# A change to a kernel

A Trainium2 kernel in raw Bass. Each change is traced through the code before it is run; then its result is given, and at the end why.

## The inputs

From the reference program:

~~~python
kernel_name = 'mk_decoder_postln_d2_seqx_r4_229e72'
~~~

The reference program's inputs, by name, type and shape:

~~~text
x: float32 [4, 512, 256]
ctx_1024: float32 [4, 1601, 256]
fside_1xSxS2_0: float32 [1, 512, 1601]
mask_BxS2_if1: int32 [4, 1601]
L0_attn_theta_K: float32 [256, 256]
L0_attn_theta_V: float32 [256, 256]
L0_attn_theta_Q: float32 [256, 256]
L0_attn_W0: float32 [256, 256]
L0_attn_b0: float32 [256]
L0_xattn_W1: float32 [256, 256]
L0_xattn_b1: float32 [256]
L0_xattn_W2: float32 [256, 256]
L0_xattn_b2: float32 [256]
L0_ffn_Wr: float32 [256, 8]
L0_ffn_br: float32 [8]
L0_ffn_Wi: float32 [8, 256, 1024]
L0_ffn_bi: float32 [8, 1024]
L0_ffn_Wg: float32 [8, 256, 1024]
L0_ffn_bg: float32 [8, 1024]
L0_ffn_Wo: float32 [8, 1024, 256]
L0_ffn_bo: float32 [8, 256]
L0_ffn_gamma: float32 [8, 256]
L0_ffn_beta: float32 [8, 256]
L1_attn_w_qkv: float32 [768, 256]
L1_attn_w_out: float32 [256, 256]
L1_xattn_Wq: float32 [256, 256]
L1_xattn_bq: float32 [256]
L1_xattn_Wk: float32 [256, 256]
L1_xattn_bk: float32 [256]
L1_xattn_Wv: float32 [256, 256]
L1_xattn_bv: float32 [256]
L1_xattn_Wo: float32 [256, 256]
L1_xattn_bo: float32 [256]
L1_ffn_ln_gamma: float32 [256]
L1_ffn_ln_beta: float32 [256]
L1_ffn_fc1_q: int32 [256, 1024]
L1_ffn_fc1_scales: float32 [2, 1024]
L1_ffn_fc1_bias: float32 [1024]
L1_ffn_fc2_q: int32 [1024, 256]
L1_ffn_fc2_scales: float32 [8, 256]
L1_ffn_fc2_bias: float32 [256]
~~~

## The kernel

This version passes the check below. Parts that the changes do not touch are left out, as marked.

~~~python
import math
from contextlib import ExitStack
import numpy as np
import concourse.bass as bass
from concourse import mybir
P = 128
B, S, D = 4, 512, 256
T = B * S
NT = T // P
KD = D // P
TPB = S // P
S2 = 1601
NK2 = (S2 + P - 1) // P
F = 1024
NF = F // P
E = 8
H, DH = 16, 16
LN_EPS = 1e-5
F32 = mybir.dt.float32
F16 = mybir.dt.float16
BF16 = mybir.dt.bfloat16
I32 = mybir.dt.int32
ALU = mybir.AluOpType
ACT = mybir.ActivationFunctionType
# ... lines 25 to 35 stand in the diff
        self.neg_half = sb("neg_half", [P, NT])
        self.half_ready = sem("half_ready")
        self.stats_ready = sem("stats_ready")
        self.mv_ready = sem("mv_ready")
        self.ve_ready = sem("ve_ready")
        self.rstd_ready = sem("rstd_ready")
        self.normed = sem("normed")
# ... lines 43 to 45 left out
    def statistics(self, dve, c, sum_ready, first=0, per=1):
        for t in range(c * TPB, (c + 1) * TPB):
            dve.wait_ge(sum_ready, first + t // per + 1)
            self.nc.vector.bn_stats(self.stats_buf[:, t, :], self.X[:, t, :]).then_inc(self.stats_ready, 1)
        for t in range(c * TPB, (c + 1) * TPB):
            dve.wait_ge(self.stats_ready, t + 1)
            self.nc.vector.bn_aggr(self.mv[:, t, :], self.stats_buf[:, t, :]).then_inc(self.mv_ready, 1)
    def statistics_of(self, dve, t, sum_ready):
        dve.wait_ge(sum_ready, t + 1)
        self.nc.vector.bn_stats(self.stats_buf[:, t, :], self.X[:, t, :]).then_inc(self.stats_ready, 1)
        dve.wait_ge(self.stats_ready, t + 1)
        self.nc.vector.bn_aggr(self.mv[:, t, :], self.stats_buf[:, t, :]).then_inc(self.mv_ready, 1)
    def inverse_deviation(self, pool, c, tiles=None):
# ... lines 59 to 61 left out
        self.nc.gpsimd.tensor_scalar(self.var_eps[:, g], self.mv[:, g, 1], self.eps, 1.0,
# ... lines 63 to 72 left out
    def normalize_of(self, dve, t):
        self.nc.vector.tensor_scalar(self.X[:, t, :], self.X[:, t, :], self.mv[:, t, 0:1], self.rstd[:, t:t + 1],
                                     ALU.subtract, ALU.mult).then_inc(self.normed, 1)
    def normalize(self, dve, c, out=None):
        out = self.X if out is None else out
        dve.wait_ge(self.rstd_ready, c + 1)
        for t in range(c * TPB, (c + 1) * TPB):
            self.nc.vector.tensor_scalar(out[:, t, :], self.X[:, t, :], self.mv[:, t, 0:1], self.rstd[:, t:t + 1],
                                         ALU.subtract, ALU.mult).then_inc(self.normed, 1)
# ... lines 82 to 89 left out
        nc.tensor.matmul(bank, ident, x, start=True, stop=True)
# ... lines 91 to 105 left out
def phase_ttt(nc, ctx, dram, X, XT, ident, early):
    sb = lambda n, s, dt=F32: ctx.enter_context(nc.sbuf_tensor(f"A_{n}", s, dt))
# ... lines 108 to 125 left out
    norm = Norm(ctx, nc, "A_norm", X, LN_EPS)
# ... lines 127 to 157 left out
    def four(m):
        return masks[:, m * HB:(m + 1) * HB].rearrange("p (a c) -> p a c", a=1).broadcast_to([P, TPB, HB])
# ... lines 160 to 163 left out
    with nc.Block() as block:
# ... lines 165 to 359 left out
        def _(pool):
            norm.setup(pool)
            pool.wait_ge(small_loaded, 32)
            tt = nc.gpsimd.tensor_tensor
            nc.gpsimd.memset(YI[:].rearrange("p b s -> p (b s)"), 0.0).then_inc(cleared, 1)
            def start(b):
                pool.wait_ge(packed, 2 * (b + 1))
                for q, m in enumerate((LEVELS - 1, 0)):
                    x = view(XY[:, b, q, :])
                    tt(x, view(G64[:, b, :]), four(m), ALU.mult).then_inc(start_tmp, 1)
                    pool.wait_ge(start_tmp, 2 * b + q + 1)
                    tt(x, x, four(LEVELS), ALU.add).then_inc(start_ready, 1)
            for b in range(B - 1):
                start(b)
            for n in range(small_steps):
# ... lines 375 to 379 left out
                tt(view(CT[:, n % 4, :]), view(G64[:, b, :]), four(m), ALU.mult).then_inc(mask_ready, 1)
# ... lines 381 to 392 left out
        def _(dve):
# ... lines 394 to 442 left out
            def finished(b):
                dve.wait_ge(sum_ready, NT - B + b + 1)
                for t in range(b * TPB, (b + 1) * TPB):
                    nc.vector.bn_stats(norm.stats_buf[:, t, :], X[:, t, :]).then_inc(norm.stats_ready, 1)
                for t in range(b * TPB, (b + 1) * TPB):
                    dve.wait_ge(norm.stats_ready, t + 1)
                    nc.vector.bn_aggr(norm.mv[:, t, :], norm.stats_buf[:, t, :]).then_inc(norm.mv_ready, 1)
# ... lines 450 to 468 left out
SLOTS = 256
HALVES = SLOTS // P
TILES = (2 * T + E * (SLOTS - 1)) // SLOTS
# ... lines 472 to 474 left out
WCOL = 3 * KD * F
PIECES = 4
PIECE = WCOL // PIECES
W_SLOTS = 3
# ... lines 479 to 507 left out
class Early:
    def __init__(self, ctx, nc, dram):
        self.nc, self.dram = nc, dram
        sb = lambda n, s, dt=F32: ctx.enter_context(nc.sbuf_tensor(f"early_{n}", s, dt))
        sem = lambda n: ctx.enter_context(nc.semaphore(f"early_{n}"))
        self.G, self.g = sb("G", [P, KD, D]), sb("g", [P, KD])
        self.ctxT, self.bias, self.more = sb("ctxT", [P, 2, S2]), sb("bias", [P, S2]), sb("more", [P, 2, S2])
        self.more_loaded = [sem(f"more_loaded{i}") for i in range(2)]
        self.T_parts, self.q_parts = sb("T_parts", [P, 2, KD, S2], F16), sb("q_parts", [P, 2, KD, S], F16)
        self.T_high, self.T_low, self.asked, self.q_high, self.q_low = (sem(n) for n in ("T_high", "T_low", "asked", "q_high", "q_low"))
        self.w_loaded, self.ctx_loaded, self.bias_loaded = sem("w_loaded"), sem("ctx_loaded"), sem("bias_loaded")
        self.product, self.copied, self.bias_scaled = sem("product"), sem("copied"), sem("bias_scaled")
        self.loaded, self.scaled, self.high, self.low, self.stored = (sem(f"split_{n}") for n in ("loaded", "scaled", "high", "low", "stored"))
# ... lines 521 to 524 left out
        self.parts = free[:, 1, 0:PIECE].bitcast(F16).rearrange("p (a w) -> p a w", a=2)
    def sync(self, sp):
        dram = self.dram
# ... lines 528 to 533 left out
        sp.dma_start(self.bias[:], dram["fside"][0:P]).then_inc(self.bias_loaded, 16)
# ... lines 535 to 551 left out
    def store(self, sp, n):
        e, q = divmod(n, PIECES)
        sp.dma_start(self.dram["w_split"][e, :, :, q * PIECE:(q + 1) * PIECE], self.parts).then_inc(self.stored, 16)
# ... lines 555 to 582 left out
    def context_low(self, dve, k):
        dve.wait_ge(self.T_high, k + 1)
        self.nc.vector.scalar_tensor_tensor(self.T_parts[:, 1, k, :], self.ctxT[:, k, :], C_SCALE, self.T_parts[:, 0, k, :],
                                            ALU.mult, ALU.subtract).then_inc(self.T_low, 1)
# ... lines 587 to 592 left out
    def queries_high(self, act, banks):
        for m in range(KD):
            act.wait_ge(self.asked, m + 1)
            self.nc.scalar.activation(self.q_parts[:, 0, m, :], banks[m][:], ACT.Identity, bias=self.g[:, m:m + 1]).then_inc(self.q_high, 1)
    def queries_low(self, dve, banks):
        for m in range(KD):
            dve.wait_ge(self.q_high, m + 1)
            self.nc.vector.scalar_tensor_tensor(self.q_parts[:, 1, m, :], banks[m][:], self.g[:, m:m + 1], self.q_parts[:, 0, m, :],
                                                ALU.add, ALU.subtract).then_inc(self.q_low, 1)
    def scale_bias(self, pool):
        pool.wait_ge(self.bias_loaded, 16)
        self.nc.gpsimd.tensor_scalar(self.bias[:], self.bias[:], S_SCALE, 0.0, ALU.mult, ALU.add).then_inc(self.bias_scaled, 1)
# ... lines 605 to 617 left out
class Route:
    def __init__(self, ctx, nc, dram, XT):
        self.nc, self.dram, self.XT = nc, dram, XT
        sb = lambda n, s, dt=F32: ctx.enter_context(nc.sbuf_tensor(f"route_{n}", s, dt, side="right"))
        sem = lambda n: ctx.enter_context(nc.semaphore(f"route_{n}"))
        self.Wr, self.br, self.lanes = sb("Wr", [P, KD, E]), sb("br", [P, E]), sb("lanes", [P, E])
        self.logits, self.index8 = sb("logits", [P, 2, TPB, E]), sb("index8", [P, TPB, 8], mybir.dt.uint32)
        self.top8, self.index_f = sb("top8", [P, NT, 8]), sb("index_f", [P, NT, 2])
        self.loaded, self.x_stored = sem("loaded"), sem("x_stored")
        self.routed, self.logits_ready, self.top_ready = sem("routed"), sem("logits_ready"), sem("top_ready")
        self.index_ready, self.index_known = sem("index_ready"), sem("index_known")
# ... lines 629 to 655 left out
class Pieces:
    def __init__(self):
        self.jobs = [("T", 0, 0), ("T", 0, 1), ("N", 0, 0), ("N", 0, 1), ("N", 0, 2)]
        self.first = len(self.jobs)
        self.at_tile = []
        w = SPLIT_FROM
        for n in range(NT):
            b, t = divmod(n, TPB)
            mine = []
            for i in range(2 - n % 2):
                mine.append(("W", w))
                w += 1
            if b + 1 < B:
                mine += ([("T", b + 1, 0), ("T", b + 1, 1)], [("N", b + 1, 0)], [("N", b + 1, 1), ("N", b + 1, 2)], [])[t]
            self.at_tile.append(mine)
            self.jobs += mine
        assert w == E * PIECES
        self.index = {job: j for j, job in enumerate(self.jobs)}
# ... lines 674 to 680 left out
def phase_cross0(nc, ctx, dram, X, XT, ident, early, route):
    sb = lambda n, s, dt=F32: ctx.enter_context(nc.sbuf_tensor(f"B_{n}", s, dt))
# ... lines 683 to 686 left out
    bias = sb("bias", [P, TPB - 1, S2])
# ... lines 688 to 696 left out
    norm = Norm(ctx, nc, "B_norm", X, LN_EPS)
# ... lines 698 to 740 left out
        return [pieces.index[job] for job in pieces.at_tile[n] if job[0] == "W"]
# ... lines 742 to 750 left out
    with nc.Block() as block:
        @block.sync
        def _(sp):
# ... lines 754 to 773 left out
            def store_halves(b):
                for c in range(S2 // KEY_CHUNK):
                    c0, w = chunk_at(c)
# ... lines 777 to 1094 left out
class Carried:
    def __init__(self, ctx, nc, dram):
        self.dram = dram
        self.y_rows = nc.dram_tensor("y_rows", (PAIRS * P + COLS * P, D), F32, kind="Internal").ap()
        self.scattered = [ctx.enter_context(nc.semaphore(f"carried_scattered{i}")) for i in range(N_SLOTS)]
        self.w_loaded = ctx.enter_context(nc.semaphore("carried_w_loaded"))
    def place(self, ctx, nc):
        sb = lambda n, s, dt=F32: ctx.enter_context(nc.sbuf_tensor(f"carried_{n}", s, dt, side="right"))
# ... lines 1103 to 1111 left out
def phase_moe(nc, ctx, held, dram, X, XT, ident, gathered, carried, route):
    sb = lambda n, s, dt=F32: ctx.enter_context(nc.sbuf_tensor(f"C_{n}", s, dt))
# ... lines 1114 to 1122 left out
    bias = sb("bias", [P, E, 2 * NF])
# ... lines 1124 to 1126 left out
    upto, before = sb("upto", [P, E * NT]), sb("before", [P, E * NT])
# ... lines 1128 to 1139 left out
    W = sb("W", [P, W_SLOTS, 2, WCOL], F16)
# ... lines 1141 to 1146 left out
    stats, mv, ve, rstd = sb("stats", [P, 2, 6]), sb("mv", [P, 2, 2]), sb("ve", [P, 2]), sb("rstd", [P, 2])
    neg_half, eps, fence = sb("neg_half", [P, 1]), sb("eps", [P, 1]), sb("fence", [P, 1])
# ... lines 1149 to 1168 left out
    with nc.Block(no_gpsimd_drain=True) as block:
# ... lines 1170 to 1189 left out
        def _(pe):
# ... lines 1191 to 1214 left out
            def first(s, j):
# ... lines 1216 to 1221 left out
                for i in range(2):
                    parts = [(k, a, x) for k in range(KD) for a, x in ((0, x_high), (0, x_low), (1, x_high))]
# ... lines 1224 to 1305 left out
        def _(pool):
            g = nc.gpsimd
            g.memset(neg_half[:], -0.5).then_inc(const_ready, 1)
            g.memset(eps[:], 1e-12).then_inc(const_ready, 1)
# ... lines 1310 to 1329 left out
            def finish(s, q):
                n = s * HALVES + q
                pool.wait_ge(mv_ready, n + 1)
                g.tensor_tensor(ve[:, q:q + 1], mv[:, q, 1:2], eps[:], ALU.add).then_inc(ve_ready, 1)
# ... lines 1334 to 1354 left out
        def _(dve):
# ... lines 1356 to 1396 left out
            v.tensor_scalar(bias[:, :, NF:], bias[:, :, NF:], 0.5, None, ALU.mult).then_inc(bias_ready, 1)
# ... lines 1398 to 1438 left out
            v.tensor_tensor(share[:, 1, :], top8[:, :, 1], top8[:, :, 0], ALU.subtract).then_inc(difference_ready, 1)
# ... lines 1440 to 1445 left out
            def rest_x(s):
                dve.wait_ge(x_high_ready, s + 1)
                v.tensor_tensor(x_low[:, s % 2], xT_ps[:], x_high[:, s % 2], ALU.subtract).then_inc(x_low_ready, 1)
# ... lines 1449 to 1454 left out
            def rest_h(s, q):
                pair = s * NF // 2 + q
                dve.wait_ge(h_high_ready, pair + 1)
                v.tensor_tensor(h_low[:, s % 2, 2 * q:2 * q + 2, :], h[:, pair % 2], h_high[:, s % 2, 2 * q:2 * q + 2, :],
                                ALU.subtract).then_inc(h_low_ready, 1)
            def residual(s, q):
# ... lines 1461 to 1465 left out
                v.bn_stats(stats[:, q, :], R[:, s % 2, q, :]).then_inc(stats_ready, 1)
                dve.wait_ge(stats_ready, n + 1)
                v.memset(fence[:], 0.0)
                v.bn_aggr(mv[:, q, :], stats[:, q, :]).then_inc(mv_ready, 1)
            def scale(s, q):
# ... lines 1471 to 1475 left out
                v.tensor_scalar(o, R[:, s % 2, q, :], mv[:, q, 0:1], rstd[:, q:q + 1], ALU.subtract, ALU.mult).then_inc(n_ready, 1)
# ... lines 1477 to 1503 left out
PARTS = 2
# ... lines 1505 to 1514 left out
SPLIT_SLOTS = 4
class HeadPlaces:
    def __init__(self, ctx, nc, name, n_keys, extra, causal, qd, kd, mask_rows, consts, loaded, early, stored):
        self.loaded, self.early, self.stored = loaded, early, stored
        slots = len(loaded)
        self.qd, self.kd, self.mask_rows, self.consts, self.slots, self.causal = qd, kd, mask_rows, consts, slots, causal
        self.R = STACK + extra
        sb = lambda n, s, dt=F32: ctx.enter_context(nc.sbuf_tensor(f"{name}_{n}", s, dt))
        self.KS, self.QS = sb("KS", [P, slots, 2, n_keys], F16), sb("QS", [P, slots, 2, S], F16)
        self.chunks = (n_keys + S - 1) // S
        self.maxima = sb("maxima", [P, 2, 2, STRIPS // 2 * TPB, self.chunks])
        self.top = sb("top", [P, 2, STRIPS // 2 * TPB])
        self.neg_parts = sb("neg_parts", [P, 2, 2, STRIPS // 2 * TPB], F16)
        self.neg_rows = sb("neg_rows", [STRIPS * 2 * TPB, 2, P], F16)
        self.inv = sb("inv", [P, TPB, STRIPS])
        self.consts_loaded = ctx.enter_context(nc.semaphore(f"{name}_consts_loaded"))
        self.loads = 16 * (8 if causal else 10)
# ... lines 1532 to 1549 left out
class Heads:
    def __init__(self, ctx, nc, name, n_keys, places, V, ATT, idents, tri, ahead, behind, order, start=None):
        self.nc, self.n_keys, self.causal, self.start = nc, n_keys, places.causal, start
        self.places, self.KS, self.QS, self.slots, self.R = places, places.KS, places.QS, places.slots, places.R
        self.V, self.ATT, self.tri, self.ahead, self.behind = V, ATT, tri, ahead, behind
        self.ident, self.ident_half, self.ident_score = idents
        self.tiles = [(kt, min(P, n_keys - kt * P)) for kt in range((n_keys + P - 1) // P)]
        self.L = len(self.tiles)
        self.chunks = places.chunks
        self.cw = -(-n_keys // self.chunks)
        assert (self.chunks - 1) * (self.cw - 1) + self.cw == n_keys or self.chunks == 1
        self.n_max = 2 * TPB * self.chunks
        self.n_scores = STRIPS * self.L
        self.n_ops = self.n_scores // 3 * 2 + 1
        assert self.n_scores % 3 == 1
        self.order = order.split()
        held = lambda kinds: sum(kind in kinds for kind in self.order)
        assert (held("SB"), held("MB"), held("V"), held("R"), held("T")) == (self.n_ops, self.n_max, self.L, 1, 1)
        self.turns = 2 if 2 * self.n_scores <= 36 else 1
        self.ring = 18
        sb = lambda n, s, dt=F32: ctx.enter_context(nc.sbuf_tensor(f"{name}_{n}", s, dt))
        ps = lambda n, s, dt=F32: ctx.enter_context(nc.psum_tensor(f"{name}_{n}", s, dt))
        sem = lambda n: ctx.enter_context(nc.semaphore(f"{name}_{n}"))
        self.probs = sb("probs", [P, self.turns * self.ring, S])
        self.maxima, self.top, self.neg_parts, self.neg_rows, self.inv = places.maxima, places.top, places.neg_parts, places.neg_rows, places.inv
        self.av = sb("av", [P, S])
        self.pair_ps, self.single_ps = ps("pair", [P, 2, S]), ps("single", [P, S])
        self.max_ps = [ps(f"max{i}", [P, 2, S]) for i in range(2)]
        self.av_ps = ps("av_ps", [P, S])
        self.av_cleared = sem("av_cleared")
        self.rows_loaded = [sem(f"rows_loaded{i}") for i in range(self.slots)]
        self.filled, self.read = sem("filled"), sem("read")
        self.top_ready, self.high_ready, self.neg_ready = sem("top_ready"), sem("high_ready"), sem("neg_ready")
        self.scored, self.exp_done, self.valued = sem("scored"), sem("exp_done"), sem("valued")
        self.av_copied, self.inv_ready = sem("av_copied"), sem("inv_ready")
        self.row_loads = 16 * 2
# ... lines 1586 to 1699 left out
    def score_bank(self, i):
        return self.single_ps if i % 3 == 2 else self.pair_ps[:, i % 3, :]
# ... lines 1702 to 1737 left out
    def tensor(self, pe):
        pe.wait_ge(self.places.consts_loaded, 64)
        n = 0
        for kind, k in self.walk():
# ... lines 1742 to 1758 left out
            if kind == "T":
                if k == GROUPS - 2 and self.start is not None:
# ... lines 1761 to 1768 left out
    def exponentials(self, act, s):
        g, i, w = self.op_parts(s)
        act.wait_ge(self.scored, s + 1)
        before = self.tiles_before(g, i + w - 1)
# ... lines 1773 to 1775 left out
        src = self.single_ps[:] if i % 3 == 2 else self.pair_ps[:, 0:w, :]
# ... lines 1777 to 1791 left out
    def negate(self, dve, n, g):
# ... lines 1793 to 1799 left out
        v.tensor_scalar(self.neg_parts[:, :, 0], top, -1.0 / SCORE, None, ALU.mult).then_inc(self.high_ready, 1)
        dve.wait_ge(self.high_ready, g + 1)
        v.scalar_tensor_tensor(self.neg_parts[:, :, 1], top, -1.0 / SCORE, self.neg_parts[:, :, 0],
                               ALU.mult, ALU.subtract).then_inc(self.neg_ready, 1)
# ... lines 1804 to 1808 left out
    def divide(self, dve, n, g):
# ... lines 1810 to 1814 left out
        v.tensor_tensor(self.ATT[:, :, g * STRIPS * DH:(g + 1) * STRIPS * DH].rearrange("p t (u d) -> p t u d", d=DH), token[:, :, :, 0:DH],
                        self.inv[:].rearrange("p t (u a) -> p t u a", a=1).broadcast_to([P, TPB, STRIPS, DH]), ALU.mult).then_inc(self.read, 1)
    def vector(self, dve):
        self.nc.vector.memset(self.av_ps[:], 0.0).then_inc(self.av_cleared, 1)
        n = 0
        for kind, k in self.walk():
# ... lines 1821 to 1823 left out
                self.copy_rows(dve, n, k)
            if kind == "X":
                self.start.vector(dve, START_ITEMS[k])
            if kind == "T":
# ... lines 1828 to 1841 stand in the diff
            self.shift_ready, self.bias_ready, self.based = sem("shift_ready"), sem("bias_ready"), sem("based")
            self.need = 48
    def make_banks(self, ctx):
        self.turn_ps = [ctx.enter_context(self.nc.psum_tensor(f"{self.name}_turn{i}", [P, S], F32)) for i in range(KD)]
        self.out_ps = [ctx.enter_context(self.nc.psum_tensor(f"{self.name}_out{i}", [P, 2, D], F32)) for i in range(2)]
    def sync(self, sp):
        sp.dma_start(self.W[:], self.WoT.rearrange("(k p) d -> p k d", p=P)).then_inc(self.loaded, 16)
        if self.bias is not None:
            bo, bv = self.bias
# ... lines 1851 to 1855 left out
    def attended_half(self, pe, c, h):
        if c >= 1:
            pe.wait_ge(self.copied, KD * (c - 1) + h + 1)
        for t in range(TPB):
            last = self.nc.tensor.transpose(self.turn_ps[h][:, t * P:(t + 1) * P], self.ATT[:, t, c * D + h * P:c * D + (h + 1) * P], self.ident[:])
        last.then_inc(self.turned, 1)
    def shift(self, pe):
        pe.wait_ge(self.loaded, self.need)
        for k in range(KD):
            last = self.nc.tensor.matmul(self.out_ps[0][:, 0, :], self.bv[:, k:k + 1].broadcast_to([P, P]), self.W[:, k, :], start=(k == 0), stop=(k == KD - 1))
        last.then_inc(self.shift_ready, 1)
    def project(self, pe, c):
        pe.wait_ge(self.copied, KD * (c + 1))
        if c == 0:
            pe.wait_ge(self.loaded, self.need)
            if self.bias is not None:
# ... lines 1872 to 1874 left out
    def project_pair(self, pe, j):
        if j >= 2:
            pe.wait_ge(self.sum_ready, j - 1)
        for q in range(2):
            t = 2 * j + q
            for k in range(KD):
                last = self.nc.tensor.matmul(self.out_ps[j % 2][:, q, :], self.XT[:, k, t * P:(t + 1) * P], self.W[:, k, :], start=(k == 0), stop=(k == KD - 1))
# ... lines 1882 to 1906 left out
    def base(self, pool, c):
        pool.wait_ge(self.bias_ready, 1)
        x = self.X[:, c * TPB:(c + 1) * TPB, :]
        self.nc.gpsimd.tensor_tensor(x, x, self.bo[:].rearrange("p (a d) -> p a d", a=1).broadcast_to([P, TPB, D]), ALU.add).then_inc(self.based, 1)
# ... lines 1911 to 1913 left out
    def add_pair(self, dve, j):
        if self.bias is not None:
# ... lines 1916 to 1925 left out
class FeedForwardWeights:
    def __init__(self, ctx, nc, dram, XT, dst, loaded, stored):
        self.nc, self.dst, self.loaded, self.stored = nc, dst, loaded, stored
        sem = lambda n: ctx.enter_context(nc.semaphore(f"W_{n}"))
        self.src = ((dram["L1_ffn_fc2_q"], dram["L1_ffn_fc2_scales"]), (dram["L1_ffn_fc1_q"], dram["L1_ffn_fc1_scales"]))
        self.q, self.w = XT[:, 0, :], XT[:, 1, :]
        self.parts = ctx.enter_context(nc.sbuf_tensor("W_parts", [P, 2, KD * F], F16, side="right"))
        self.shifted, self.scaled, self.high, self.low = (sem(n) for n in ("shifted", "scaled", "high", "low"))
# ... lines 1934 to 1940 left out
    def split(self, pool, i):
# ... lines 1942 to 1949 left out
        g.tensor_copy(self.parts[:, 0, :], self.w).then_inc(self.high, 1)
        pool.wait_ge(self.high, i + 1)
        g.tensor_tensor(self.parts[:, 1, :], self.w, self.parts[:, 0, :], ALU.subtract).then_inc(self.low, 1)
        if i == 0:
            pool.wait_ge(self.low, 1)
            pool.dma_start(self.dst, self.parts[:]).then_inc(self.stored, 16)
# ... lines 1956 to 1967 left out
class LastStart:
    def __init__(self, ctx, nc, dram, X, XT, ATT, ident, weights):
        sb = lambda n, s, dt=F32: ctx.enter_context(nc.sbuf_tensor(f"F_{n}", s, dt, side="right"))
        sem = lambda n: ctx.enter_context(nc.semaphore(f"F_{n}"))
        self.nc, self.dram, self.X, self.XT, self.ATT, self.ident, self.weights = nc, dram, X, XT, ATT, ident, weights
        self.after = OutProjection(ctx, nc, "Eo", X, XT, ATT, ident, dram["cross_WoT"], (dram["bo"], dram["bv"]), "right")
        self.norm_in = Norm(ctx, nc, "F_in", X, 1e-5, "right")
        self.gamma, self.beta = sb("gamma", [P, KD]), sb("beta", [P, KD])
        self.HT, self.HT_parts = sb("HT", [P, 2, KD, S]), sb("HT_parts", [P, B, 2, KD, S], F16)
        self.scale_loaded = sem("scale_loaded")
        self.turned, self.copied, self.ht_high, self.ht_low = sem("turned"), sem("copied"), sem("ht_high"), sem("ht_low")
    def use_banks(self, banks):
        self.after.turn_ps = [banks[0][:, h, :] for h in range(KD)]
        self.after.out_ps = [banks[1][:, i, :].rearrange("p (q d) -> p q d", d=D) for i in range(2)]
    def normed_tile(self, t):
        c = t // TPB
        return self.ATT[:, t % TPB, c * D:(c + 1) * D]
# ... lines 1985 to 2015 left out
    def normed_again(self, dve, c):
        dve.wait_ge(self.norm_in.rstd_ready, c + 1)
        dve.wait_ge(self.after.turned, KD * (c + 1))
        for t in range(c * TPB, (c + 1) * TPB):
            self.nc.vector.tensor_scalar(self.normed_tile(t), self.X[:, t, :], self.norm_in.mv[:, t, 0:1], self.norm_in.rstd[:, t:t + 1],
                                         ALU.subtract, ALU.mult).then_inc(self.norm_in.normed, 1)
    def vector(self, dve, item):
        v, after = self.nc.vector, self.after
# ... lines 2024 to 2054 left out
    def low(self, pool, c):
        pool.wait_ge(self.ht_high, c + 1)
        self.nc.gpsimd.tensor_tensor(self.HT_parts[:, c, 1], self.HT[:, c % 2], self.HT_parts[:, c, 0], ALU.subtract).then_inc(self.ht_low, 1)
    def pool(self, pool):
        after, norm_in = self.after, self.norm_in
# ... lines 2060 to 2100 left out
def phase_self(nc, ctx, dram, X, XT, ident, ATT, carried, loaded):
    qd, kd = (nc.dram_tensor(f"D_{n}", (3, UNITS, DH, S), F16, kind="Internal").ap() for n in ("qd", "kd"))
    V = ctx.enter_context(nc.sbuf_tensor("D_V", [P, TPB, UNITS * VW], F32))
    ident_half, ident_score = (ctx.enter_context(nc.sbuf_tensor(f"D_{n}", [P, P], F16)) for n in ("ident_half", "ident_score"))
    w, tri, share = carried.w, carried.tri, carried.share
    stored = [ctx.enter_context(nc.semaphore(f"D_stored{n}")) for n in range(SPLIT_SLOTS)]
    places = HeadPlaces(ctx, nc, "Dh", S, CAUSAL, True, qd, kd, None, (dram["self_k_rows"], dram["self_q_rows"]), loaded, 4,
                        [(stored[n], 32 * B) for n in range(SPLIT_SLOTS)])
    with ExitStack() as own:
        sb = lambda n, s, dt=F32: own.enter_context(nc.sbuf_tensor(f"D_{n}", s, dt))
        sem = lambda n: own.enter_context(nc.semaphore(f"D_{n}"))
# ... lines 2112 to 2115 left out
        parts = sb("parts", [P, SPLIT_SLOTS, PARTS, S], F16)
# ... lines 2117 to 2119 left out
        norm = Norm(own, nc, "D_norm", X, LN_EPS)
# ... lines 2121 to 2123 left out
        product, high_ready, low_ready = (sems(n, SPLIT_SLOTS) for n in ("product", "high_ready", "low_ready"))
# ... lines 2125 to 2129 left out
        with nc.Block(no_gpsimd_drain=True) as block:
            @block.sync
            def _(sp):
# ... lines 2133 to 2141 left out
                for b in range(B):
                    for n, (which, hf) in enumerate(items):
                        u = slice(b * H + hf * (H // KD), b * H + (hf + 1) * (H // KD))
                        dst, both, again = ((qd, slice(1, 3), 0), (kd, slice(0, 2), 2))[which]
                        sp.wait_ge(low_ready[n], b + 1)
                        sp.dma_start(dst[both, u].rearrange("g u d s -> (u d) g s"), parts[:, n]).then_inc(stored[n], 16)
                        sp.dma_start(dst[again, u].rearrange("u d s -> (u d) s"), parts[:, n, 0, :]).then_inc(stored[n], 16)
            @block.tensor
            def _(pe):
# ... lines 2151 to 2157 left out
                def half(b, n):
                    which, hf = items[n]
                    if b >= 1:
                        pe.wait_ge(low_ready[n], b)
# ... lines 2162 to 2181 left out
            def _(act):
                def high(b, n):
# ... lines 2184 to 2186 left out
                    nc.scalar.activation(parts[:, n, 0, :], banks[n][:], ACT.Copy, scale=factor[items[n][0]]).then_inc(high_ready[n], 1)
# ... lines 2188 to 2217 left out
            def _(dve):
# ... lines 2219 to 2229 left out
                def low(b, n):
                    dve.wait_ge(high_ready[n], b + 1)
                    v.scalar_tensor_tensor(parts[:, n, 1, :], banks[n][:], factor[items[n][0]], parts[:, n, 0, :],
                                           ALU.mult, ALU.subtract).then_inc(low_ready[n], 1)
                def rest_x(b):
                    for h in range(KD):
                        at = slice(b * S, (b + 1) * S)
                        dve.wait_ge(copied, KD * b + h + 1)
                        v.tensor_tensor(x_low[:, h, at], turn_ps[h][:], x_high[:, h, at], ALU.subtract).then_inc(x_low_ready, 1)
# ... lines 2239 to 2241 left out
                v.scalar_tensor_tensor(w_low[:], w[:], W_SCALE, w_high[:], ALU.mult, ALU.subtract).then_inc(w_low_ready, 1)
# ... lines 2243 to 2262 left out
                    if b + 2 < B:
                        norm.statistics(dve, b + 2, sum_ready)
                    low(b, 3)
    with ExitStack() as own:
# ... lines 2267 to 2272 stand in the diff
    mask_rows = nc.dram_tensor("E_mask_rows", (B, 1, 2, S2), F16, kind="Internal").ap()
    V = ctx.enter_context(nc.sbuf_tensor("E_V", [P, NK2, UNITS * VW], F32))
    ident_half = ctx.enter_context(nc.sbuf_tensor("E_ident_half", [P, P], F16))
    KC = S2 // KEY_CHUNK
# ... lines 2277 to 2283 left out
    ITEMS = len(items)
    key_at = [p for p, (_, c) in enumerate(items) if c is not None]
    row_stored, *stored = ([ctx.enter_context(nc.semaphore(f"E_{n}{i}")) for i in range(2)] for n in ("row_stored", "stored0_", "stored1_"))
    places = HeadPlaces(ctx, nc, "Eh", S2, 1, False, qd, kd, mask_rows, (dram["cross_k_rows"], dram["cross_q_rows"]), loaded, 1,
                        [(row_stored[i], 16 * (KEYS // 2)) for i in range(2)] + [(stored[i][m], 16 * (ITEMS // 2)) for i in range(2) for m in range(2)])
# ... lines 2289 to 2293 left out
    with ExitStack() as own:
        sb = lambda n, s, dt=F32: own.enter_context(nc.sbuf_tensor(f"E_{n}", s, dt))
        sem = lambda n: own.enter_context(nc.semaphore(f"E_{n}"))
        sems = lambda n, k: [sem(f"{n}{i}") for i in range(k)]
        wq, w_parts = sb("wq", [P, KD, D]), sb("w_parts", [P, 2, 2, KD, D], F16)
        bq, bk = (sb(n, [P, 2]) for n in ("bq", "bk"))
        rotary = sb("rotary", [P, 4, S2])
        mask = sb("mask", [P, S2], I32)
# ... lines 2302 to 2312 stand in the diff
        w_scaled, w_high, w_low, bias_scaled = (sem(n) for n in ("w_scaled", "w_high", "w_low", "bias_scaled"))
        ctx_loaded, mask_loaded = sems("ctx_loaded", RING), sems("mask_loaded", RING)
        bias_loaded = sem("bias_loaded")
        product, rotated, summed, kept, high_ready, low_ready = (sem(n) for n in ("product", "rotated", "summed", "kept", "high_ready", "low_ready"))
        keep_ready, row_ready = sem("keep_ready"), sem("row_ready")
        v_product, v_copied, chunk_read = sem("v_product"), sem("v_copied"), sem("chunk_read")
        ones_ready, cast_ready = sem("ones_ready"), sem("cast_ready")
        def part_of(p):
            b, c = items[p]
            if c is None:
                return b, None, 0, S
            return b, b * KC + c, starts[c], widths[c]
        def chunk(n, a, k, first, end):
            _, _, c0, w = part_of(key_at[n])
            return halves[:, 2 * KD * c0:2 * KD * (c0 + w)].rearrange("p (a k w) -> p a k w", a=2, w=w)[:, a, k, first:end]
        def first_sync(sp):
            def load_context(n):
                b, _, c0, w = part_of(key_at[n])
                if n >= RING:
                    sp.wait_ge(chunk_read, n - RING + 1)
                at = slice(2 * KD * c0, 2 * KD * (c0 + w))
                sp.dma_start(halves[:, at], dram["ctx_parts"][b, :, at]).then_inc(ctx_loaded[n % RING], 16)
            def load_mask(n):
                b, _, c0, w = part_of(key_at[n])
                if n >= RING:
                    sp.wait_ge(keep_ready, n - RING + 1)
                sp.dma_start(mask[:, c0:c0 + w], dram["mask"][b, :, c0:c0 + w]).then_inc(mask_loaded[n % RING], 16)
# ... lines 2340 to 2353 left out
            def store(p):
                b, n, c0, w = part_of(p)
                if n is not None:
                    sp.wait_ge(row_ready, n + 1)
                    sp.dma_start(mask_rows[b, :, :, c0:c0 + w], mask_row[:, n % 2:n % 2 + 1, 0:w].broadcast_to([1, 2, w])).then_inc(row_stored[n % 2], 16)
                sp.wait_ge(low_ready, p + 1)
                dst, first, last = (qd, slice(2, 6), slice(0, 2)) if n is None else (kd, slice(0, 4), slice(4, 6))
                u = slice(b * H, (b + 1) * H)
                sp.dma_start(dst[first, u, :, c0:c0 + w].rearrange("g u d s -> (u d) g s"),
                             parts[:, p % 2].rearrange("p a m s -> p (a m) s")[:, :, 0:w]).then_inc(stored[p % 2][0], 16)
                sp.dma_start(dst[last, u, :, c0:c0 + w].rearrange("m u d s -> (u d) m s"), parts[:, p % 2, 0, :, 0:w]).then_inc(stored[p % 2][1], 16)
            for p in range(ITEMS):
                n = part_of(p)[1]
                if n is not None and 1 <= n < KEYS - RING + 1:
# ... lines 2368 to 2372 left out
        def first_tensor(pe):
            mm = nc.tensor.matmul
            def project(p):
                b, n, c0, w = part_of(p)
                if p >= 2:
                    pe.wait_ge(rotated, p - 1)
                for m in range(2):
                    out, cols = pair_ps[p % 2][:, m, 0:w], slice(m * P, (m + 1) * P)
                    for k in range(KD):
                        if n is None:
# ... lines 2383 to 2387 left out
            def key(n):
# ... lines 2389 to 2405 left out
                pe.sem_inc(chunk_read, 1)
# ... lines 2407 to 2412 left out
            for p in range(2, ITEMS):
                b, n, _, _ = part_of(p)
                if n is not None:
# ... lines 2416 to 2421 left out
        def first_scalar(act):
# ... lines 2423 to 2431 left out
            def row(n):
                w = part_of(key_at[n])[3]
# ... lines 2434 to 2436 left out
                nc.scalar.activation(mask_row[:, n % 2, 0:w], keep[0:1, n % 2, 0:w], ACT.Copy, bias=-MASK, scale=MASK / SCALE).then_inc(row_ready, 1)
            def high(n):
                w = part_of(n)[3]
                act.wait_ge(kept, n + 1)
# ... lines 2441 to 2447 stand in the diff
                act.wait_ge(w_scaled, i + 1)
                nc.scalar.copy(place.rearrange("p k e -> p (k e)"), staged[:, i, :]).then_inc(w_high, 1)
            for c in range(2, B):
                copy_turned(nc, act, XT, after.turn_ps, c, after.turned, after.copied)
# ... lines 2452 to 2454 left out
            for p in range(ITEMS):
                n = part_of(p)[1]
                if n is not None:
# ... lines 2458 to 2461 left out
        def first_gpsimd(pool):
            tt = nc.gpsimd.tensor_tensor
# ... lines 2464 to 2467 left out
            for i, (high, low) in enumerate(((w_parts[:, 0, 0], w_parts[:, 1, 0]), (w_parts[:, 0, 1], w_parts[:, 1, 1]))):
                pool.wait_ge(w_high, i + 1)
                flat = lambda x: x.rearrange("p k e -> p (k e)")
                tt(flat(low), staged[:, i, :], flat(high), ALU.subtract).then_inc(w_low, 1)
            after.pool(pool)
            pool.wait_ge(wq_loaded, 32)
            nc.gpsimd.tensor_scalar(wq[:].rearrange("p k e -> p (k e)"), wq[:].rearrange("p k e -> p (k e)"),
                                    E_SCALE * E_QUERY, 0.0, ALU.mult, ALU.add).then_inc(w_scaled, 1)
# ... lines 2476 to 2490 stand in the diff
        def first_vector(dve):
            v = nc.vector
            v.tensor_copy(ident_half[:], ident[:]).then_inc(cast_ready, 1)
            after.vector(dve)
            def keep_of(n):
                _, _, c0, w = part_of(key_at[n])
                dve.wait_ge(mask_loaded[n % RING], 16 * (n // RING + 1))
                if n >= 2:
                    dve.wait_ge(kept, key_at[n - 2] + 1)
                    dve.wait_ge(row_ready, n - 1)
                v.tensor_scalar(keep[:, n % 2, 0:w], mask[:, c0:c0 + w], 0.0, SCALE, ALU.not_equal, ALU.mult).then_inc(keep_ready, 1)
            for n in range(ITEMS):
                b, kn, c0, w = part_of(n)
                bias = bq if kn is None else bk
                if kn is not None:
                    keep_of(kn)
                    if kn < KC:
                        dve.wait_ge(turn_loaded[kn], 16)
                    if kn == 0:
                        dve.wait_ge(bias_loaded, 16)
                        v.tensor_scalar(bk[:], bk[:], E_SCALE, None, ALU.mult).then_inc(bias_scaled, 1)
                        dve.wait_ge(bias_scaled, 1)
                elif b == 0:
                    dve.wait_ge(wq_loaded, 32)
# ... lines 2515 to 2538 stand in the diff
        heads = Heads(own, nc, "Eh", S2, places, V, ATT, (ident, ident_half, None), None, 6, 2,
                      "M S M S M S S M V S M S M V M S S M V S M M S S M S V M S M S V M S S M V M S S M "
                      "V M S S M V M S S M M S M S M S V M S M S V M S S M V S M S M S V R S M S M V S T", start)
        start.use_banks(heads.max_ps)
        with nc.Block(no_gpsimd_drain=True) as block:
            @block.sync
            def _(sp):
                first_sync(sp)
                sp.wait_ge(low_ready, ITEMS)
# ... lines 2548 to 2561 left out
            def _(pe):
                first_tensor(pe)
                pe.wait_ge(rotated, ITEMS)
# ... lines 2565 to 2567 left out
            def _(act):
                first_scalar(act)
                act.wait_ge(low_ready, ITEMS)
# ... lines 2571 to 2578 left out
def phase_last(nc, ctx, dram, X, XT, ident, ATT, weight_parts, out, start):
    sb = lambda n, s, dt=F32: ctx.enter_context(nc.sbuf_tensor(f"F_{n}", s, dt))
# ... lines 2581 to 2586 left out
    after, norm_in, gamma, beta, HT, HT_parts = start.after, start.norm_in, start.gamma, start.beta, start.HT, start.HT_parts
    after.make_banks(ctx)
    w1_parts = start.weights.parts
# ... lines 2590 to 2592 left out
    norm_out = Norm(ctx, nc, "F_out", X, LN_EPS)
# ... lines 2594 to 2597 left out
    with nc.Block() as block:
# ... lines 2599 to 2659 left out
        def _(act):
            def turn(c):
                for h in range(KD):
# ... lines 2663 to 2665 left out
                    nc.scalar.activation(HT[:, c % 2, h, :], turn_ps[h][:], ACT.Identity,
                                         bias=beta[:, h:h + 1], scale=gamma[:, h:h + 1]).then_inc(copied, 1)
                act.wait_ge(copied, KD * (c + 1))
                nc.scalar.copy(HT_parts[:, c, 0], HT[:, c % 2]).then_inc(ht_high, 1)
            def sigmoid(n):
# ... lines 2671 to 2673 left out
                nc.scalar.activation(sig[:, n % 2, :], y1_ps[n % 2][:], ACT.Sigmoid, bias=b1[:, n % NF:n % NF + 1]).then_inc(sig_ready, 1)
            def high(n):
# ... lines 2676 to 2679 left out
                nc.scalar.copy(hidden_parts[:, c % 2, 0, j, :], hidden[:, n % 4, :]).then_inc(hidden_high, 1)
# ... lines 2681 to 2696 left out
        def _(pool):
            tt = nc.gpsimd.tensor_tensor
            def low(n):
                c, j = divmod(n, NF)
                pool.wait_ge(hidden_high, n + 1)
                tt(hidden_parts[:, c % 2, 1, j, :], hidden[:, n % 4, :], hidden_parts[:, c % 2, 0, j, :], ALU.subtract).then_inc(hidden_low, 1)
# ... lines 2703 to 2777 left out
def lay_out(a, columns):
# ... lines 2779 to 2795 left out
    parts = {"steps": np.arange(E) * SLOTS, "tiles": np.arange(TILES),
# ... lines 2797 to 2837 left out
def build_program(nc, dram, out):
    with ExitStack() as ctx:
        X = ctx.enter_context(nc.sbuf_tensor("X", [P, NT, D], F32))
        XT = ctx.enter_context(nc.sbuf_tensor("XT", [P, KD, T], F32))
        ident = ctx.enter_context(nc.sbuf_tensor("ident", [P, P], F32))
# ... lines 2843 to 2883 left out
    arrays, dram = {}, {}
# ... lines 2885 to 2887 left out
        dram[name] = nc.dram_tensor(f"in_{name}_dram", v.shape, mybir.dt.from_np(v.dtype), kind="ExternalInput").ap()
# ... lines 2889 to 2892 left out
~~~

## The check

Each version is built for the chip and then run in the instruction-level simulator with its race detector on. The run must end, and the outputs must be finite and agree with the reference within bounds. A version can fail by a data race, a semaphore race, a deadlock, NaN or inf, wrong values, a read of memory that it has not written, or a refusal by the build. The simulator fills memory that was never written with NaN and refuses most reads of bytes that still belong to an earlier tile. The race detector takes semaphore waits and drains, with what follows from them, as order. Queue order serves between TensorE's matmuls and transposes, except in the row-tile case below; on another engine it does not order a compute instruction's write after an earlier compute instruction's read, whatever the distance. It also counts as data races, when nothing orders them, two engines on one PSUM bank and 32-partition quadrant, reads included; two matmuls from different row tiles of one tiling mode into one bank and quadrant; and two Pool instructions in which different Q7 cores both read or both write the same 16 partitions, the cores being counted from each operand's start partition. A wait on an engine's compute instruction covers its earlier compute instructions. Most reads of SBUF or PSUM bytes last written under another tensor's name are refused, padding included.

## Change 1, to the kernel above

~~~diff
--- before.py
+++ after.py
@@ -25,11 +25,11 @@
 AX_X = mybir.AxisListType.X
 ds = bass.ds
 class Norm:
-    def __init__(self, ctx, nc, name, X, eps, side=None):
+    def __init__(self, ctx, nc, name, X, eps, side=None, stats=None):
         self.nc, self.X, self.eps = nc, X, eps
         sb = lambda n, s: ctx.enter_context(nc.sbuf_tensor(f"{name}_{n}", s, F32, side=side))
         sem = lambda n: ctx.enter_context(nc.semaphore(f"{name}_{n}"))
-        self.stats_buf = sb("stats", [P, NT, 6])
+        self.stats_buf = sb("stats", [P, NT, 6]) if stats is None else stats
         self.mv = sb("mv", [P, NT, 2])
         self.var_eps = sb("var_eps", [P, NT])
         self.rstd = sb("rstd", [P, NT])
@@ -1828,14 +1828,14 @@
                 self.divide(dve, n, k)
             n += kind in "MBRT"
 class OutProjection:
-    def __init__(self, ctx, nc, name, X, XT, ATT, ident, WoT, bias, side=None):
+    def __init__(self, ctx, nc, name, X, XT, ATT, ident, WoT, bias, side=None, W=None, stats=None):
         self.nc, self.X, self.XT, self.ATT, self.ident, self.WoT, self.bias, self.name = nc, X, XT, ATT, ident, WoT, bias, name
         sem = lambda n: ctx.enter_context(nc.semaphore(f"{name}_{n}"))
         sb = lambda n, shape: ctx.enter_context(nc.sbuf_tensor(f"{name}_{n}", shape, F32, side=side))
-        self.norm = Norm(ctx, nc, f"{name}_norm", X, LN_EPS, side)
+        self.norm = Norm(ctx, nc, f"{name}_norm", X, LN_EPS, side, stats)
         self.loaded, self.turned, self.copied = sem("loaded"), sem("turned"), sem("copied")
         self.out_ready, self.sum_ready, self.turned_back, self.copied_back = sem("out_ready"), sem("sum_ready"), sem("turned_back"), sem("copied_back")
-        self.W = sb("W", [P, KD, D])
+        self.W = sb("W", [P, KD, D]) if W is None else W
         self.need = 16
         if bias is not None:
             self.bo, self.bv = sb("bo", [P, D]), sb("bv", [P, KD])
@@ -2267,6 +2267,7 @@
         run_heads(nc, Heads(own, nc, "Dh", S, places, V, ATT, (ident, ident_half, ident_score), tri, 6, 4,
                             "S V B S T B B V B S R V B B V S S M M"))
 QUERY_PLACES = (6, 9, 12, 15)
+SUMS = 3
 def phase_cross1(nc, ctx, last, dram, X, XT, ident, ATT, weight_parts, loaded, weights_moved):
     qd = nc.dram_tensor("E_qd", (2 * 3, UNITS, DH // 2, S), F16, kind="Internal").ap()
     kd = nc.dram_tensor("E_kd", (2 * 3, UNITS, DH // 2, S2), F16, kind="Internal").ap()
@@ -2302,11 +2303,12 @@
         keep = sb("keep", [P, 2, CW], BF16)
         halves = sb("halves", [P, 2 * KD * S2], F16)
         mask_row = sb("mask_row", [1, 2, CW], F16)
-        t, other = sb("t", [P, 2, 2, S]), sb("other", [P, 2, S])
+        t, other = sb("t", [P, SUMS, 2, S]), sb("other", [P, 2, S])
         parts = sb("parts", [P, 2, PARTS, 2, S], F16)
         staged = t[:].rearrange("p a m s -> p (a m) s")
         pair_ps = [own.enter_context(nc.psum_tensor(f"E_pair{i}", [P, 2, S], F32)) for i in range(2)]
-        after = OutProjection(own, nc, "Do", X, XT, ATT, ident, dram["self_WoT"], None)
+        after = OutProjection(own, nc, "Do", X, XT, ATT, ident, dram["self_WoT"], None, W=other[:, 0, :].rearrange("p (k d) -> p k d", d=D),
+                              stats=other[:, 1, 0:NT * 6].rearrange("p (t s) -> p t s", s=6))
         after.make_banks(own)
         v_ps = after.out_ps
         wk_loaded, wv_loaded, wq_loaded, turn_loaded = sem("wk_loaded"), sem("wv_loaded"), sem("wq_loaded"), sems("turn_loaded", KC)
@@ -2441,7 +2443,7 @@
                 if n >= 2:
                     for m in range(2):
                         act.wait_ge(stored[n % 2][m], 16 * (n // 2))
-                nc.scalar.copy(parts[:, n % 2, 0, :, 0:w], t[:, n % 2, :, 0:w]).then_inc(high_ready, 1)
+                nc.scalar.copy(parts[:, n % 2, 0, :, 0:w], t[:, n % SUMS, :, 0:w]).then_inc(high_ready, 1)
             for c in range(2):
                 copy_turned(nc, act, XT, after.turn_ps, c, after.turned, after.copied)
             for i, place in enumerate((w_parts[:, 0, 0], w_parts[:, 0, 1])):
@@ -2476,15 +2478,24 @@
             def lower(n):
                 w = part_of(n)[3]
                 pool.wait_ge(high_ready, n + 1)
-                tt(parts[:, n % 2, 1, :, 0:w], t[:, n % 2, :, 0:w], parts[:, n % 2, 0, :, 0:w], ALU.subtract).then_inc(low_ready, 1)
+                tt(parts[:, n % 2, 1, :, 0:w], t[:, n % SUMS, :, 0:w], parts[:, n % 2, 0, :, 0:w], ALU.subtract).then_inc(low_ready, 1)
+            def keys_kept(n):
+                b, kn, c0, w = part_of(n)
+                pool.wait_ge(summed, n + 1)
+                if kn is None:
+                    pool.sem_inc(kept, 1)
+                else:
+                    tt(t[:, n % SUMS, :, 0:w], t[:, n % SUMS, :, 0:w], keep[:, kn % 2:kn % 2 + 1, 0:w].broadcast_to([P, 2, w]), ALU.mult).then_inc(kept, 1)
             def first_loads(a):
                 for i in range(2):
                     pool.wait_ge(row_stored[i], 16 * (KC // 2))
                     for m in range(2):
                         pool.wait_ge(stored[i][m], 16 * len(range(i, QUERY_PLACES[0] + 1, 2)))
                 places.load_pair(pool, 0, a)
+            keys_kept(0)
             for n in range(ITEMS):
-                pool.wait_ge(kept, n + 1)
+                if n + 1 < ITEMS:
+                    keys_kept(n + 1)
                 lower(n)
                 if n - QUERY_PLACES[0] - 2 in (0, 1):
                     first_loads(n - QUERY_PLACES[0] - 2)
@@ -2515,24 +2526,18 @@
                     v.tensor_scalar(bq[:], bq[:], E_SCALE * E_QUERY, None, ALU.mult).then_inc(bias_scaled, 1)
                     dve.wait_ge(bias_scaled, 2)
                 dve.wait_ge(product, n + 1)
-                if n >= 2:
-                    dve.wait_ge(low_ready, n - 1)
+                if n >= SUMS:
+                    dve.wait_ge(low_ready, n - SUMS + 1)
                 if n >= 1:
                     dve.wait_ge(summed, n)
                 for m in range(2):
-                    v.scalar_tensor_tensor(t[:, n % 2, m, 0:w], pair_ps[n % 2][:, m, 0:w], bias[:, m:m + 1],
+                    v.scalar_tensor_tensor(t[:, n % SUMS, m, 0:w], pair_ps[n % 2][:, m, 0:w], bias[:, m:m + 1],
                                            rotary[:, 2 * m, c0:c0 + w], ALU.add, ALU.mult)
                     last = v.scalar_tensor_tensor(other[:, m, 0:w], pair_ps[n % 2][:, 1 - m, 0:w], bias[:, 1 - m:2 - m],
                                                   rotary[:, 2 * m + 1, c0:c0 + w], ALU.add, ALU.mult)
                 last.then_inc(rotated, 1)
                 dve.wait_ge(rotated, n + 1)
-                v.tensor_tensor(t[:, n % 2, :, 0:w], t[:, n % 2, :, 0:w], other[:, :, 0:w], ALU.add).then_inc(summed, 1)
-                dve.wait_ge(summed, n + 1)
-                if kn is None:
-                    dve.sem_inc(kept, 1)
-                else:
-                    v.tensor_tensor(t[:, n % 2, :, 0:w], t[:, n % 2, :, 0:w], keep[:, kn % 2:kn % 2 + 1, 0:w].broadcast_to([P, 2, w]),
-                                    ALU.mult).then_inc(kept, 1)
+                v.tensor_tensor(t[:, n % SUMS, :, 0:w], t[:, n % SUMS, :, 0:w], other[:, :, 0:w], ALU.add).then_inc(summed, 1)
     with ExitStack() as own:
         beside = FeedForwardWeights(last, nc, dram, XT, weight_parts, *weights_moved)
         start = LastStart(last, nc, dram, X, XT, ATT, ident, beside)
~~~

### Trace

1. Hunks in order.
   - `Norm` gains `stats`; `stats_buf` may be a given access pattern.
   - `OutProjection` gains `W` and `stats`; the `sb("W", ...)` allocation may be skipped.
   - `SUMS = 3` is new.
   - `t` grows from `[P, 2, 2, S]` to `[P, SUMS, 2, S]`. `after.W` becomes a view of `other[:, 0]` and `after`'s statistics a view of `other[:, 1, 0:96]`.
   - ACT's `high` and Pool's `lower` index `t` by `n % SUMS`.
   - Pool gains `keys_kept`, which waits on `summed` and increments `kept`, one item ahead of `lower`.
   - DVE's loop waits `low_ready` at distance SUMS, and loses the wait on `summed` at `n + 1`, the `sem_inc` and the mask multiply.

2. Shapes and legality. `other[:, 0, :]` is 512 fp32 per partition and becomes `[P, 2, 256]`, which is KD by D. `NT * 6` is 96, at most 512, and becomes `[P, 16, 6]`. The uses `self.W[:]`, `self.W[:, k, :]` and `self.stats_buf[:, t, :]` fit those shapes. Space per partition: `t` adds 4096 bytes, while W frees 2048 and stats 384, a net gain of 1664. The total cannot be formed from the printed lines. The Pool multiply has SBUF operands only, fp32 with a bf16 broadcast `keep`, all starting at partition 0. No PSUM is touched, and each Q7 core stays on its own 16 partitions.

3. `staged` is now a view with six rows. The printed uses are `staged[:, i, :]` for i of 0 and 1, which are still `t[:, 0, 0]` and `t[:, 0, 1]`. The loads into it are left out; rows 0 to 3 keep their addresses relative to `t`, so nothing printed moves.

4. Is W still being read by PE when DVE first writes `other`? DVE runs `after.vector(dve)` before the item loop, and `add_pair` consumes the projection outputs for every pair. Its waits are left out, but adding an output requires that product to be complete, which puts the matmul reads of W first. For the statistics, `bn_aggr` increments `mv_ready`; the reciprocal deviation on Pool needs `mv`, and `normalize` has `dve.wait_ge(self.rstd_ready, c + 1)`. If `after.vector` normalizes, as its role implies, the last `bn_aggr` read precedes item 0 by that chain. Both views carry the tensor name of `other`, so no foreign-name read arises.

5. Does the three-slot ring of `t` hold? At item 3, DVE waits `low_ready` at `3 - 3 + 1 = 1`, which is `lower(0)`. That came after `high_ready` 1, so ACT's read of slot 0 and Pool's multiply are both covered. At item 6 the wait is 4, covering item 3, the same slot. At the last item N it is `N - 2`, covering item `N - 3`. The reuse of `other` at item n is held by `dve.wait_ge(summed, n)`, and the add itself by `rotated`, n + 1.

6. Is `keep` safe on Pool? `keep_of(kn)` precedes the item's add on DVE, and Pool waits `summed` at `n + 1`; a wait on an engine's compute instruction covers its earlier compute instructions. The write of `keep` is ordered before Pool's read. For its reuse, `keep_of` waits `kept` at `key_at[n - 2] + 1`, so this rests on `kept` being counted in order.

7. Can the look-ahead deadlock? Pool's order is K(0), K(1), L(0), K(2), L(1), K(3), L(2), with K for `keys_kept` and L for `lower`. K(n+1) needs DVE's item n+1, which needs `low_ready` of `n - 1`, that is L(n-2). L(n-2) stands before K(n). DVE's wait on `kept` concerns items at or before n-1, also already issued. No cycle appears on the printed lines; ACT's full order is partly left out.

8. Who increments `kept`, and in what order? For a key item it is the engine multiply's completion, `.then_inc(kept, 1)`. For a query item it is `pool.sem_inc(kept, 1)`, a sequencer operation. The Trainium skill's PSUM page says sequencer-only instructions wait only for earlier ones to be dispatched, so such an increment may fire while an engine instruction is in flight. In the old DVE form, item n's `sem_inc` followed `dve.wait_ge(summed, n + 1)`; that add came after item n-1's multiply on the same queue, so the wait covered that multiply.

9. Does the new form keep such a cover? `QUERY_PLACES` begins at 6, and `first_loads` counts stores over `range(i, QUERY_PLACES[0] + 1, 2)`, so item 6 is the first query and item 5 is a key. Pool's run there:
   - K(5): waits `summed` 6, issues the multiply on `t[:, 2]`, which will raise `kept` from 5 to 6.
   - L(4): waits `high_ready` 5, issues the subtract.
   - K(6): waits `summed` 7, then `sem_inc(kept)`.

   The suspicion: does `summed` 7, or any wait between, imply that K(5)'s multiply has finished? DVE's item 6 waits `wq_loaded` 32, `bias_scaled` 2, `product` 7, `low_ready` 4, `summed` 6 and its own `rotated`. `low_ready` 4 is L(3), which Pool issued before K(5). As a query, it calls no `keep_of`, so it has no wait on `kept`. Item 5's earlier `keep_of` waits on `kept` of item 3. `high_ready` 5 comes from `high(4)`, which needs `kept` 5, met by K(4).

10. Could PE carry the missing order? The printed `project(6)` waits `rotated` at 5, a DVE signal of item 4 that does not depend on K(5). The SP stores wait on `low_ready`, but nothing printed feeds a store's wait for `low_ready` 5 or more back into `summed` 7. L(4) follows K(5) on Pool, yet no instruction waits for L(4) before K(6).

11. Consequence. With `kept` at 5, the `sem_inc` of item 6 may bring it to 6 while K(5)'s multiply is still writing `t[:, 2]`. ACT's `act.wait_ge(kept, n + 1)` in `high(5)` waits for 6, so either increment can meet it. DVE's `keep_of(7)`, waiting `kept` at `key_at[5] + 1 = 6`, has the same weakness. If item 6's increment meets the wait, ACT reads unmasked or half-written sums. The same pattern recurs at 9, 12 and 15.

12. Correction to the force of step 11: in simulated time the multiply may well finish before `summed` 7 arrives, so the values may come out right. The detector judges order, not timing, and the two increments on `kept` lack an order. The one doubt is whether the detector treats a Pool `sem_inc` as ordered behind earlier Pool engine work.

13. Weighing. Ring distance, buffer sharing and deadlock close on printed waits or on plausible ones. The unclosed place is `pool.sem_inc(kept, 1)` behind an in-flight `.then_inc(kept, 1)`. It is a semaphore with two unordered increments and a wait either can satisfy; the dependent data race on `t` would follow from it. The forecast is a semaphore race on `kept`, first met at query item 6.

Verdict before the run: it fails with a semaphore race (chance of passing: 24 in 100).

### Result

The version failed with a semaphore race.

~~~text
SemaphoreRace: Pool (I-16211) increments semaphore 222:E_kept from 6 to 7 and is not ordered after Activation (I-21635)'s wait for it >= 6, which can be met by Pool (I-16207) (incremented it to 6) and also by this update: on hardware the wait may pass after either.
~~~

## Trying a fix

Step 11, resting on steps 8 and 9, found it: I-16207 is K(5)'s multiply, raising E_kept to 6; I-16211 is item 6's `pool.sem_inc(kept, 1)`, 6 to 7; the wait for 6 is `high(5)`'s. A repair can order each bare increment behind the preceding item's.

~~~diff
--- before.py
+++ after.py
@@ -2484,4 +2484,5 @@
                 pool.wait_ge(summed, n + 1)
                 if kn is None:
+                    pool.wait_ge(kept, n)
                     pool.sem_inc(kept, 1)
                 else:
~~~

At a query item n, Pool now waits for `kept` at n, the sum of items 0 to n-1, so the bare increment follows all increments that a wait for n counted. Those multiplies are already issued ahead of it on Pool, so no new cycle arises, and the semaphore's total is unchanged. What remains is a second fault hidden so far, most likely in the reuse of `other` for W and statistics, whose last readers stand in left-out lines. Chance of passing: 85 in 100.

The patched version passed the check.

The run confirms that no race, deadlock or wrong value is left that the check reports, including over `other`, where the forecast guessed at left-out lines; the patched version was not run on a chip. The patch cures the fault. It gives up only Pool's freedom to reach `lower(n - 1)` at a query before the preceding multiply has finished; the multiply on Pool and the three slots of `t` stay.

## Why change 1 failed

The rule: a semaphore increment by a sequencer instruction such as `sem_inc`, with no wait or drain that covers them, does not show that earlier engine instructions have finished; the Trainium skill's PSUM page states this of an increment on a nop. Before the change the increment and the multiply were both on DVE, and `dve.wait_ge(summed, n + 1)` covered the preceding item's multiply.

Results on a chip could be wrong: the increment can fire while the multiply is in flight, and Activation would then copy unmasked sums of `t`. That outcome was not run.

The trace in hindsight. Steps 8, 9 and 10 and the Activation wait in step 11 decided it, and they hold.

One claim in step 11 goes too far: the data behind DVE's `keep_of(7)` are not exposed in the same way. Taking every place outside `QUERY_PLACES` as a key, key 7 is item 8, and by then DVE's item 7 has waited for `low_ready` 5, which is L(4); Pool issued it after the multiply of item 5, so that wait covers the multiply.

Step 9's claim that item 6 is a query rests on `QUERY_PLACES`, as the item list is left out; the move from 6 to 7 agrees with it. Step 4 rests on left-out lines of `after.vector`, and steps 3, 7 and 10 partly on left-out lines.

The first result settles step 12's doubt: the detector does not treat the Pool `sem_inc` as ordered behind earlier Pool work. The recurrence at items 9, 12 and 15 was not run by itself. No data race on `t` was reported for the patched version, whose wait orders the multiply first, and none on `other`, which agrees with steps 4 and 5.

To carry over. When a stage that counts items in one semaphore moves to another engine, and some items count by a bare `sem_inc`, check that each bare increment is ordered on the new engine after the engine instructions whose increments an earlier wait counts, or after that wait itself; a wait that covers the previous item's engine instruction does it. A wait that covered it through queue neighbours on the old engine may cover nothing on the new one.
